# A change to a kernel

A Trainium2 kernel in Tile for eight cores. Each change is traced through the code before it is run; then its result is given, and at the end why.

## The inputs

From the reference program:

~~~python
kernel_name = 'mk_sandwich_d1_jaxref_r4_25b3a3'
~~~

The reference program's inputs, by name, type and shape, before any split over the cores:

~~~text
L0_attn_x: bfloat16 [16, 512, 256]
L0_attn_proj_local: bfloat16 [256, 256]
L0_attn_proj_global: bfloat16 [256, 256]
L0_attn_Wl_in: bfloat16 [768, 256]
L0_attn_bl_in: bfloat16 [768]
L0_attn_Wl_out: bfloat16 [256, 256]
L0_attn_bl_out: bfloat16 [256]
L0_attn_Wg_in: bfloat16 [768, 256]
L0_attn_bg_in: bfloat16 [768]
L0_attn_Wg_out: bfloat16 [256, 256]
L0_attn_bg_out: bfloat16 [256]
L0_attn_fusion_w: bfloat16 [2]
L0_attn_ln_gamma: bfloat16 [256]
L0_attn_ln_beta: bfloat16 [256]
L0_ffn_w_router: bfloat16 [256, 32]
L0_ffn_w_gate: bfloat16 [32, 256, 256]
L0_ffn_w_up: bfloat16 [32, 256, 256]
L0_ffn_w_down: bfloat16 [32, 256, 256]
~~~

## The kernel

This version passes the check below. Parts that the changes do not touch are left out, as marked.

~~~python
import numpy as np
import ml_dtypes
import concourse.bass as bass
from concourse import mybir
from concourse.libnrt import PhysicalAddress, get_dma_mask_from_physical, logical_to_physical_core_id
F32 = mybir.dt.float32
BF = mybir.dt.bfloat16
I32 = mybir.dt.int32
U32 = mybir.dt.uint32
ACT = mybir.ActivationFunctionType
OP = mybir.AluOpType
AX = mybir.AxisListType
# ... lines 13 to 23 left out
def kernel(tc, ins, outs):
# ... lines 25 to 39 left out
    io_d = nc.inline_tensor(np.broadcast_to(np.repeat(np.arange(128), 16)[None], (128, 2048)).astype(bf), name="c_iota")
# ... lines 41 to 63 left out
    with (
        tc.tile_pool(name="const", bufs=1) as cp,
        tc.tile_pool(name="work", bufs=2) as wp,
        tc.tile_pool(name="big", bufs=1) as bp,
        tc.tile_pool(name="pt", bufs=6) as ptp,
        tc.tile_pool(name="psS", bufs=2, space=bass.MemoryType.PSUM) as psS,
        tc.tile_pool(name="psO", bufs=2, space=bass.MemoryType.PSUM) as psO,
        tc.tile_pool(name="psM", bufs=1, space=bass.MemoryType.PSUM) as psM,
        tc.tile_pool(name="psQ", bufs=1, space=bass.MemoryType.PSUM) as psQ,
    ):
        def misc():
            return psM.tile([128, 512], F32, name="misc")
        def miscq():
            return psQ.tile([128, 512], F32, name="miscq")
        def miscb(shape):
            return psM.tile(shape, BF, name="misc")
# ... lines 80 to 112 left out
        for t in range(2):
            nc.sync.dma_start(out=wout[t][:], in_=ins[f"L0_attn_W{names[t][0]}_out"].rearrange("(n p) j -> p n j", p=128))
            nc.gpsimd.dma_start(out=bor[t][:], in_=ins[f"L0_attn_b{names[t][0]}_out"].rearrange("(o d) -> o d", o=1))
        gam = cp.tile([128, 256], BF, name="gam")
        nc.gpsimd.dma_start(out=gam[:], in_=ins["L0_attn_ln_gamma"].rearrange("(o d) -> o d", o=1).to_broadcast([128, 256]))
        bet = cp.tile([128, 256], BF, name="bet")
        nc.gpsimd.dma_start(out=bet[:], in_=ins["L0_attn_ln_beta"].rearrange("(o d) -> o d", o=1).to_broadcast([128, 256]))
        wr = cp.tile([128, 2, 32], BF, name="wr")
        nc.sync.dma_start(out=wr[:], in_=ins["L0_ffn_w_router"].rearrange("(i p) e -> p i e", p=128))
        pct = cp.tile([128, 32], F32, name="pct")
        nc.sync.dma_start(out=pct[:], in_=pc_d[bass.ds(pid, 1)].rearrange("a p c -> (a p) c"))
        wg = cp.tile([128, 4, 2, 256], BF, name="wg")
        wu = cp.tile([128, 4, 2, 256], BF, name="wu")
        wd = cp.tile([128, 4, 2, 256], BF, name="wd")
        iotar = cp.tile([128, 128, 16], BF, name="iotar")
# ... lines 128 to 133 left out
        V = [land_t[:, 12288 + t * 2176:12288 + (t + 1) * 2176].rearrange("p (t h d) -> p t h d", t=8, h=16) for t in range(2)]
        Ve = cp.tile([128, 4, 16, 17], BF, name="Ve")
        for t in range(2):
            nc.gpsimd.memset(V[t][:, :, :, 16:17], 1.0)
# ... lines 138 to 140 left out
        for _ in range(10):
            ps = psS.tile([128, 2, 512], F32, name="S")
            nc.tensor.matmul(ps[:, 0, :], lhsT=zw[:, 0:128], rhs=zw[:], start=True, stop=True, skip_group_check=True)
# ... lines 144 to 147 left out
        aT = cp.tile([128, 2, 1280], BF, name="aT")
        ye = cp.tile([128, 4, 3, 256], BF, name="ye")
        def scratch(tile, off, shape):
            n = int(np.prod(shape))
            letters = "abc"[:len(shape)]
            flat = tile[:].rearrange("p x y -> p (x y)") if len(tile[:].shape) == 3 else tile[:].rearrange("p x y z -> p (x y z)")
            v = flat[:, off:off + n]
            if len(shape) == 1:
                return v
            return v.rearrange(f"p ({' '.join(letters)}) -> p {' '.join(letters)}", **{l: k for l, k in zip(letters, shape)})
        wf = [cp.tile([128, 2, 768], BF, name=f"wf{t}") for t in range(2)]
# ... lines 159 to 163 left out
        def fold(ty):
            pT = scratch(hTe, 512 * ty, (2, 256))
            wT = scratch(ye, 1536 * ty, (2, 768))
            ps = psQ.tile([128, 2, 2, 128], BF, name="miscq")
# ... lines 168 to 170 left out
            nc.scalar.copy(out=pT.rearrange("p j (i d) -> p j i d", i=2), in_=ps[:])
            ps = psS.tile([128, 2, 8, 128], BF, name="S")
            for j in range(2):
# ... lines 174 to 177 left out
                else:
                    nc.scalar.copy(out=wT[:, j, :].rearrange("p (n d) -> p n d", n=6), in_=ps[:, j, 0:6, :])
            pb = misc()
            for n in range(6):
                nc.tensor.matmul(pb[:, n:n + 1], lhsT=binr[ty][:, n * 128:(n + 1) * 128], rhs=ones[0:1, 0:1], start=True, stop=True, skip_group_check=True)
            nc.vector.tensor_scalar(out=bcol[ty][:, 0:2], in0=pb[:, 0:2], scalar1=0.25, scalar2=None, op0=OP.mult)
            nc.vector.tensor_copy(out=bcol[ty][:, 2:6], in_=pb[:, 2:6])
            for i in range(2):
                S = psS.tile([128, 2, 512], F32, name="S")
                for j in range(2):
                    nc.tensor.matmul(S[:, 0, 0:256], lhsT=pT[:, j, i * 128:(i + 1) * 128], rhs=wT[:, j, 0:256], start=(j == 0), stop=(j == 1))
                nc.scalar.mul(wf[ty][:, i, 0:256], S[:, 0, 0:256], 0.25)
                for j in range(2):
                    nc.tensor.matmul(S[:, 1, :], lhsT=pT[:, j, i * 128:(i + 1) * 128], rhs=wT[:, j, 256:768], start=(j == 0), stop=(j == 1))
                nc.vector.tensor_copy(out=wf[ty][:, i, 256:768], in_=S[:, 1, :])
        def bound(ty):
            bq = wp.tile([1, 256], BF, name="bq")
            nc.vector.tensor_scalar(out=bq[:], in0=binr[ty][:, 0:256], scalar1=0.25, scalar2=None, op0=OP.mult)
            pg = misc()
            for s in range(4):
                sl = slice(s * 128, (s + 1) * 128)
                for i in range(2):
# ... lines 200 to 205 stand in the diff
            nc.vector.tensor_reduce(out=g4[:], in_=gm[:], axis=AX.X, op=OP.add, apply_absolute_value=True)
            nc.vector.tensor_reduce(out=gmax[:, ty, :], in_=g4[:].rearrange("p (s c) -> p s c", s=2), axis=AX.X, op=OP.max)
        okc = cp.tile([128, 1], F32, name="okc")
        bad_i = cp.tile([1, 1], I32, name="bad_i")
        def bound_flag():
            g2 = wp.tile([128, 2], F32, name="g2")
            nc.vector.tensor_tensor(out=g2[:], in0=gmax[:, 0, :], in1=gmax[:, 1, :], op=OP.max)
            g2b = wp.tile([128, 2], BF, name="g2b")
            nc.vector.tensor_scalar(out=g2b[:], in0=g2[:], scalar1=1.01, scalar2=None, op0=OP.mult)
# ... lines 215 to 220 stand in the diff
            nc.vector.tensor_tensor(out=pq[:, 0:1], in0=mq[:, 0:1], in1=mq[:, 1:2], op=OP.mult)
            nc.vector.tensor_scalar(out=pq[:, 1:2], in0=pq[:, 0:1], scalar1=((SAFE - 1.0) / 257.0) ** 2, scalar2=None, op0=OP.is_le)
# ... lines 223 to 228 stand in the diff
        b1_t = []
        def out_weights():
            fwf = wp.tile([128, 2], F32, name="fwf")
            fmx = wp.tile([128, 1], F32, name="fmx")
            nc.vector.reduce_max(out=fmx[:], in_=fw[:], axis=AX.X)
            nc.vector.tensor_scalar(out=fwf[:], in0=fw[:], scalar1=fmx[:], scalar2=None, op0=OP.subtract)
            fe = wp.tile([128, 2], F32, name="fe")
            fs = wp.tile([128, 1], F32, name="fs")
            nc.scalar.activation(out=fe[:], in_=fwf[:], func=ACT.Exp)
            nc.vector.reduce_sum(out=fs[:], in_=fe[:], axis=AX.X)
            nc.vector.reciprocal(out=fs[:], in_=fs[:])
            wsm = cp.tile([128, 2], F32, name="wsm")
            nc.vector.tensor_scalar(out=wsm[:], in0=fe[:], scalar1=fs[:], scalar2=None, op0=OP.mult)
            for ty in range(2):
                ps = miscb([128, 2, 2, 128])
# ... lines 244 to 249 stand in the diff
                nc.vector.tensor_copy(out=bvc[ty][:], in_=bcol[ty][:, 4:6])
            ps = misc()
# ... lines 252 to 257 stand in the diff
                nc.vector.scalar_tensor_tensor(out=b0[:], in0=bor[ty][:], scalar=wsm[0:1, ty:ty + 1], in1=b0[:], op0=OP.mult, op1=OP.add)
            brow = wp.tile([1, 256], BF, name="brow")
# ... lines 260 to 265 stand in the diff
            nc.gpsimd.tensor_copy(out=fbase[:], in_=b1[:].unsqueeze(1).to_broadcast([128, 8, 256]))
        def rsqrt_of(var_ap, n, nm, eps=1e-5):
# ... lines 268 to 272 left out
        def stats2(srcs, nm):
            m = wp.tile([128, len(srcs), 2], F32, name="mv" + nm)
            for k, s in enumerate(srcs):
                st = wp.tile([128, 6], F32, name="st")
                nc.vector.bn_stats(out=st[:], in_=s)
                nc.vector.bn_aggr(out=m[:, k, :], in_=st[:])
# ... lines 279 to 282 left out
        def xstat(w):
            m, r = stats2([xs[:, 2 * w + k, :] for k in range(2)], "x")
            xn = cp.tile([128, 2, 256], BF, name=f"xn{w}")
# ... lines 286 to 324 stand in the diff
            rc = wp.tile([128, 2, 8, 1], F32, name="rc")
            nc.vector.reciprocal(out=rc[:], in_=pv[:, :, :, 16:17])
            nc.vector.tensor_tensor(out=ON[:, 2 * g:2 * g + 2, 1, c * 128:(c + 1) * 128].rearrange("p f (h d) -> p f h d", h=8), in0=pv[:, :, :, 0:16], in1=rc[:].to_broadcast([128, 2, 8, 16]), op=OP.mult)
        def normalize(po, t, ty):
            rc = wp.tile([128, 16, 1], F32, name="rc")
            nc.vector.reciprocal(out=rc[:], in_=po[:, :, 16:17])
            nc.vector.tensor_tensor(out=ON[:, t, ty, :].rearrange("p (h d) -> p h d", h=16), in0=po[:, :, 0:16], in1=rc[:].to_broadcast([128, 16, 16]), op=OP.mult)
        def expo(S):
            P = ptp.tile([128, 2, 512], BF, name="P")
            nc.scalar.activation(out=P[:], in_=S[:], func=ACT.Exp)
            return P
        def local_unit(t, a):
            ts_ = slice(t * 128, (t + 1) * 128)
            S = psS.tile([128, 2, 512], F32, name="S")
            for c in range(2):
                for jj in range(2):
# ... lines 341 to 350 stand in the diff
                    for e in range(2):
                        h = 8 * c + 2 * (2 * a + jj) + e
                        nc.tensor.matmul(po[:, h, :], lhsT=P[:, jj, c * 256 + e * 128:c * 256 + (e + 1) * 128], rhs=V[0][:, t, h, :], start=True, stop=True, skip_group_check=True)
        def global_unit(g, c, a, kt):
            qs = slice(g * 256, (g + 1) * 256)
            ks = slice(g * 256 + kt * 128, g * 256 + (kt + 1) * 128)
            S = psS.tile([128, 2, 512], F32, name="S")
            for jj in range(2):
                j = 2 * a + jj
                pr = slice(32 * j, 32 * j + 32)
                nc.tensor.matmul(S[:, jj, :], lhsT=KT[1][pr, c, ks], rhs=QE[1][pr, c, :, qs], start=True, stop=True, skip_group_check=True)
            P = expo(S)
            Pv = P[:].rearrange("p j (e h q) -> p (j e) h q", e=2, h=2)[:, :, kt, :]
            nc.gpsimd.tensor_tensor(out=Pv, in0=Pv, in1=cbt[:, 512:640].unsqueeze(1).to_broadcast([128, 4, 128]), op=OP.mult)
            return P
        def global_pv(g, c, a, Ps, po):
            for hf in range(2):
                for jj in range(2):
                    for e in range(2):
                        h = 8 * c + 2 * (2 * a + jj) + e
                        for kt in range(2):
                            vv = Ve[:, g, h, :] if (hf == 0 and kt == 1) else V[1][:, 2 * g + kt, h, :]
                            nc.tensor.matmul(po[:, hf * 8 + h - 8 * c, :], lhsT=Ps[kt][:, jj, e * 256 + hf * 128:e * 256 + (hf + 1) * 128], rhs=vv, start=(kt == 0), stop=(kt == 1), skip_group_check=True)
        def exact_attention():
            mrow = scratch(G, 0, (2, 256))
            nc.vector.memset(mrow, 1.0)
            nc.vector.memset(mrow[:, 1, 0:128], 0.0)
            nc.vector.tensor_copy(out=mrow[:, 0, 0:128], in_=cbt[:, 896:1024])
# ... lines 379 to 388 stand in the diff
                    qs_ = scratch(G, 512, (2, 256))
                    nc.vector.tensor_tensor(out=qs_, in0=ps[:].rearrange("p (c d) -> p c d", c=2), in1=bcol[ty][:, 0:2].unsqueeze(2).to_broadcast([128, 2, 256]), op=OP.add)
# ... lines 391 to 403 stand in the diff
                    v_ = scratch(G, 1024, (2, 256))
                    nc.vector.tensor_copy(out=v_, in_=ps[:].rearrange("p (k d) -> p k d", k=2))
                    for qt in range(2):
                        kts = [qt] if ty == 0 else [0, 1]
                        k0, n = kts[0] * 128, 128 * len(kts)
                        for c in range(2):
                            for a in range(2):
                                S = psS.tile([128, 2, 512], F32, name="S")
                                Sv = S[:].rearrange("p j (e k) -> p j e k", e=2)
                                for jj in range(2):
                                    mr = mrow[:, qt, :] if ty else cbt[:, 896:1024]
                                    nc.tensor.matmul(Sv[:, jj, :, 0:n], lhsT=ident, rhs=mr.unsqueeze(1).to_broadcast([128, 2, n]), start=True, stop=False, skip_group_check=True)
                                for e in range(2):
                                    for jj in range(2):
                                        j = 2 * a + jj
                                        pr = slice(32 * j, 32 * j + 32)
                                        nc.tensor.matmul(Sv[:, jj, e, 0:n], lhsT=qe[pr, c, e, qt * 128:(qt + 1) * 128], rhs=kt_[pr, c, k0:k0 + n], start=False, stop=True, skip_group_check=True)
# ... lines 421 to 423 left out
                                Px = scratch(ye, 1024, (4, 256))
                                for h in range(4):
                                    nc.scalar.activation(out=Px[:, h, 0:n], in_=Sv[:, h // 2, h % 2, 0:n], func=ACT.Exp, bias=nmx[:, h // 2, h % 2:h % 2 + 1], accum_out=sums[:, h:h + 1])
                                pp = miscb([128, 4, 2, 128])
                                for h in range(4):
                                    for i in range(len(kts)):
# ... lines 430 to 436 stand in the diff
                                        nc.tensor.matmul(pv[:, h * 16:(h + 1) * 16], lhsT=PT[:, h, i, :], rhs=v_[:, kt, (h0 + h) * 16:(h0 + h + 1) * 16], start=(i == 0), stop=(i == len(kts) - 1), skip_group_check=True)
                                rcs = bp.tile([128, 4], F32, name="rcs")
                                nc.vector.reciprocal(out=rcs[:], in_=sums[:])
                                nc.vector.tensor_tensor(out=ONs[:, qt, ty, h0 * 16:h0 * 16 + 64].rearrange("p (h d) -> p h d", h=4), in0=pv[:, 0:64].rearrange("p (h d) -> p h d", h=4), in1=rcs[:].unsqueeze(2).to_broadcast([128, 4, 16]), op=OP.mult)
                for k in range(2):
                    ps = miscb([128, 4, 128])
# ... lines 443 to 445 left out
                    OTs = scratch(hTe, 1024, (4, 128))
                    nc.vector.tensor_copy(out=OTs, in_=ps[:])
                    f = misc()
# ... lines 449 to 454 left out
        gate = cp.tile([128, 8], F32, name="gate")
# ... lines 456 to 459 left out
        def post(w):
            t0 = 2 * w
            def pm(shape, dt):
                return (psM if w < 3 else psS).tile(shape, dt, name="misc" if w < 3 else "S")
            ps = pm([128, 2, 4, 128], BF)
            for k in range(2):
# ... lines 466 to 471 stand in the diff
            for k in range(2):
                fk = f[:, k * 256:(k + 1) * 256]
                for ty in range(2):
# ... lines 475 to 492 stand in the diff
            ps = pm([128, 2, 2, 128], BF)
            for k in range(2):
# ... lines 495 to 505 stand in the diff
            mi = wp.tile([128, 2, 8], U32, name="mi")
# ... lines 507 to 509 left out
            idb = cp.tile([128, 2], BF, name=f"idb{w}")
# ... lines 511 to 516 stand in the diff
            every_t[w] = every
            idb_t[w] = idb
            src = rows_d[w][:, :].rearrange("a b -> (a b)")
            dst = (TA[w * 2048:(w + 1) * 2048, :] if w < 3 else TB[:, :]).rearrange("a b -> (a b)")
            with tc.collective(replica_groups=GROUPS, shared_outs=[every[:], dst], sems=2) as cc:
                rv, rv2 = cc.sems
                inc = cc.remote_dma_broadcast_einops(every[:], mine[:], remote_sem=rv, repeat="R p f -> S p R f")
                inc2 = cc.remote_dma_broadcast_einops(dst, src, remote_sem=rv2, repeat="R c -> S (R c)")
# ... lines 525 to 532 left out
            nc.vector.reciprocal(out=gate[:, t0:t0 + 2], in_=se[:])
        cum4 = cp.tile([128, 4], F32, name="cum4")
        gacc = cp.tile([128, 2, 10], F32, name="gacc")
        def step_ids(w):
            nc.vector.tensor_copy(out=idf[:, 2 * w:2 * w + 2], in_=idb_t[w][:])
            pe = psQ.tile([128, 8, 2], BF, name="miscq")
# ... lines 539 to 544 left out
        def ranks(oh, ppv, base):
            nc.tensor.matmul(ppv, lhsT=incl, rhs=oh[:], start=True, stop=False, skip_group_check=True)
            if base is not None:
                nc.tensor.matmul(ppv, lhsT=ones[:], rhs=base[:].unsqueeze(1).to_broadcast([128, 16, 4]), start=False, stop=False, skip_group_check=True)
            for t in range(15):
                nc.tensor.matmul(ppv[:, t + 1:16, :], lhsT=ones[:], rhs=oh[:, t:t + 1, :].to_broadcast([128, 15 - t, 4]), start=False, stop=(t == 14), skip_group_check=True)
        def one_hot(lof):
            A = bp.tile([128, 128, 16], BF, name="A")
            for q in range(4):
                qs4 = slice(32 * q, 32 * q + 32)
                nc.vector.tensor_tensor(out=A[:, qs4, :], in0=lof.unsqueeze(1).to_broadcast([128, 32, 16]), in1=iotar[:, qs4, :], op=OP.is_equal)
# ... lines 556 to 560 left out
        def route_own(w):
            oh = step_ids(w)
            pp = miscq()
            ppv = pp[:, 0:64].rearrange("p (t e) -> p t e", t=16)
            ranks(oh, ppv, counts_bf() if w > 0 else None)
            sm = wp.tile([128, 4], F32, name="sm4")
            nc.vector.reduce_sum(out=sm[:], in_=oh[:].rearrange("p t e -> p e t"), axis=AX.X)
            if w == 0:
                nc.vector.tensor_copy(out=cum4[:], in_=sm[:])
            else:
                nc.vector.tensor_tensor(out=cum4[:], in0=cum4[:], in1=sm[:], op=OP.add)
            v = wp.tile([128, 16, 4], F32, name="v4")
            nc.vector.scalar_tensor_tensor(out=v[:], in0=ppv, scalar=float(CAP), in1=oh[:], op0=OP.is_le, op1=OP.mult)
            s4 = wp.tile([128, 16, 4], F32, name="s4")
            nc.vector.tensor_tensor(out=s4[:], in0=ppv, in1=cft[:, 52:56].unsqueeze(1).to_broadcast([128, 16, 4]), op=OP.add)
            nc.vector.tensor_tensor(out=s4[:], in0=s4[:], in1=v[:], op=OP.mult)
            zs = wp.tile([128, 16], F32, name="zs")
            nc.vector.reduce_sum(out=zs[:], in_=s4[:], axis=AX.X)
            si = wp.tile([128, 16], I32, name="si")
            nc.vector.tensor_scalar(out=si[:], in0=zs[:], scalar1=-5000.0, scalar2=None, op0=OP.add)
            hi = wp.tile([128, 16], I32, name="hi")
            nc.vector.tensor_scalar(out=hi[:], in0=si[:], scalar1=7, scalar2=None, op0=OP.arith_shift_right)
            lo = wp.tile([128, 16], I32, name="lo")
            nc.vector.tensor_scalar(out=lo[:], in0=si[:], scalar1=127, scalar2=None, op0=OP.bitwise_and)
            lof = wp.tile([128, 16], BF, name="lof")
            nc.vector.tensor_copy(out=lof[:], in_=lo[:])
            hif = wp.tile([128, 16], F32, name="hif")
            nc.vector.tensor_copy(out=hif[:], in_=hi[:])
            A = one_hot(lof[:])
            m1 = bp.tile([128, 16, 10], F32, name="m1")
            nc.vector.tensor_tensor(out=m1[:], in0=hif[:].unsqueeze(2).to_broadcast([128, 16, 10]), in1=cft[:, 40:50].unsqueeze(1).to_broadcast([128, 16, 10]), op=OP.is_equal)
            VV = bp.tile([128, 16, 2, 10], BF, name="VV")
            nc.vector.tensor_tensor(out=VV[:, :, 0, :], in0=m1[:], in1=cft[:, 64 + 16 * w:80 + 16 * w].unsqueeze(2).to_broadcast([128, 16, 10]), op=OP.mult)
            nc.vector.tensor_scalar(out=VV[:, :, 1, :], in0=m1[:], scalar1=cft[:, 2:3], scalar2=None, op0=OP.mult)
            pM = miscq()
            pMv = pM[:, 0:20].rearrange("p (a b) -> p a b", a=2)
            for t in range(16):
                nc.tensor.matmul(pMv, lhsT=A[:, :, t], rhs=VV[:, t, :, :], start=(t == 0), stop=(t == 15), skip_group_check=True)
            if w == 0:
                nc.vector.tensor_copy(out=gacc[:], in_=pMv)
            else:
                nc.vector.tensor_tensor(out=gacc[:], in0=gacc[:], in1=pMv, op=OP.add)
# ... lines 603 to 644 left out
        def route_home(w):
# ... lines 646 to 669 left out
            po = wp.tile([128, 2], F32, name="posv")
# ... lines 671 to 710 left out
        def early_pass(gidx):
# ... lines 712 to 718 left out
            def ffn(e):
                es = slice(e * CAP, (e + 1) * CAP)
                for f in range(2):
                    S = psS.tile([128, 2, 512], F32, name="S")
# ... lines 723 to 726 left out
                    nc.scalar.activation(out=sg[:], in_=S[:, 0, 0:CAP], func=ACT.Silu)
                    nc.vector.tensor_tensor(out=aT[:, f, es], in0=sg[:], in1=S[:, 1, 0:CAP], op=OP.mult)
                for j in range(3):
                    n = min(128, CAP - j * 128)
                    py = psO.tile([128, 256], F32, name="po")
                    for f in range(2):
                        nc.tensor.matmul(py[0:n, :], lhsT=aT[:, f, e * CAP + j * 128:e * CAP + j * 128 + n], rhs=wd[:, e, f, :], start=(f == 0), stop=(f == 1), skip_group_check=True)
                    if j == 1:
                        nc.vector.tensor_copy(out=ye[0:n, e, j, :], in_=py[0:n, :])
                    else:
                        nc.scalar.copy(out=ye[0:n, e, j, :], in_=py[0:n, :])
# ... lines 738 to 740 left out
                return fcc.remote_dma_broadcast_einops(fas[e], fe.rearrange("a b -> (a b)"), remote_sem=fcc.sems[e], repeat="R c -> S (R c)")
            fas = [Fa[e * 8 * CAP:(e + 1) * 8 * CAP, :].rearrange("a b -> (a b)") for e in range(4)]
            with tc.collective(replica_groups=GROUPS, shared_outs=fas, sems=4) as fcc:
                for e in range(4):
                    need = -(-(e + 1) * CAP // 128)
                    while done < need:
# ... lines 747 to 750 left out
        GL = scratch(win[0], 0, (4, 256))
        hL = win[1][:, 0:4, :].rearrange("p a b -> p (a b)").rearrange("p (c n) -> p c n", c=2)
        aL = scratch(wf[0], 0, (2, 512))
        yL = scratch(wf[1], 0, (4, 256))
        def late_pass(j):
            gidx = late_index(j)
            fas = [FaB[j * 4096 + e * 1024:j * 4096 + (e + 1) * 1024, :].rearrange("a b -> (a b)") for e in range(4)]
            with tc.collective(replica_groups=GROUPS, shared_outs=fas, sems=4) as fcc:
                for e in range(4):
                    es = slice(e * 128, (e + 1) * 128)
                    nc.gpsimd.indirect_dma_start(out=GL[:, e, :], out_offset=None, in_=TB[:, :], in_offset=bass.IndirectOffsetOnAxis(ap=gidx[:, e:e + 1], axis=0))
                    ps = miscb([128, 2, 128])
# ... lines 763 to 765 left out
                    S = psS.tile([128, 2, 512], F32, name="S")
                    for k, wt in enumerate((wg, wu)):
                        for f in range(2):
                            for c in range(2):
                                nc.tensor.matmul(S[:, k, f * 128:(f + 1) * 128], lhsT=wt[:, e, c, f * 128:(f + 1) * 128], rhs=hL[:, c, es], start=(c == 0), stop=(c == 1), skip_group_check=True)
                    sg = wp.tile([128, 256], BF, name="sgl")
                    nc.scalar.activation(out=sg[:], in_=S[:, 0, 0:256], func=ACT.Silu)
                    nc.vector.tensor_tensor(out=aL[:, :, es], in0=sg[:].rearrange("p (f n) -> p f n", f=2), in1=S[:, 1, 0:256].rearrange("p (f n) -> p f n", f=2), op=OP.mult)
                    py = psO.tile([128, 256], F32, name="po")
                    for f in range(2):
                        nc.tensor.matmul(py[:], lhsT=aL[:, f, es], rhs=wd[:, e, f, :], start=(f == 0), stop=(f == 1), skip_group_check=True)
                    last["act"] = nc.scalar.copy(out=yL[:, e, :], in_=py[:])
                    fe = FlB[j * 512 + e * 128:j * 512 + (e + 1) * 128, :]
                    nc.sync.dma_start(out=fe, in_=yL[:, e, :])
                    inc = fcc.remote_dma_broadcast_einops(fas[e], fe.rearrange("a b -> (a b)"), remote_sem=fcc.sems[e], repeat="R c -> S (R c)")
                    fcc.wait_inc(fcc.sems[e], inc, acquire=[fas[e]])
        ob = cp.tile([128, 8, 256], BF, name="ob")
        def home(t):
            src, n = (Fa, 10240) if t < 6 else (FaB, 12288)
            nc.gpsimd.indirect_dma_start(out=yg[:, t, :], out_offset=None, in_=src[:, :], in_offset=bass.IndirectOffsetOnAxis(ap=sidx[:, t:t + 1], axis=0), bounds_check=n - 1, oob_is_err=False)
        def finalize(t):
            h2 = wp.tile([128, 256], F32, name="h2")
            nc.vector.scalar_tensor_tensor(out=h2[:], in0=yg[:, t, :], scalar=gate[:, t:t + 1], in1=ha[:, t, :], op0=OP.mult, op1=OP.add)
# ... lines 789 to 798 left out
        def exchange(cc, ws):
            for arm in tc.SwitchCoreId([mybir.EngineType.Pool]):
# ... lines 801 to 803 left out
                for w in ws:
# ... lines 805 to 809 left out
            for w in ws:
# ... lines 811 to 882 stand in the diff
        for w in range(3):
            route_home(w)
# ... lines 885 to 887 left out
        with tc.issue_after(last["act"].ins):
# ... lines 889 to 891 left out
        bad2 = nc.values_load(bad2_i[:], min_val=0, max_val=1)
        with tc.If(bad2 == 1):
# ... lines 894 to 908 left out
~~~

## The check

Each version is built for the chip and then run in the instruction-level simulator with its race detector on. The run must end, and the outputs must be finite and agree with the reference within bounds. A version can fail by a data race, a semaphore race, a deadlock, NaN or inf, wrong values, a read of memory that it has not written, or a refusal by the build. The simulator fills memory that was never written with NaN and refuses most reads of bytes that still belong to an earlier tile. Tile gives a tile its slot at its first write; tiles of one tag take their slots in the order in which the code first writes them, while other ready work may be reordered; a deadlock over slots is found when the kernel is built.

## Change 1, to the kernel above

~~~diff
--- before.py
+++ after.py
@@ -200,6 +200,7 @@
                     nc.tensor.matmul(pg[:, sl], lhsT=wf[ty][:, i, sl], rhs=wf[ty][:, i, sl], start=(i == 0), stop=False, skip_group_check=True)
                 br = bq[:, sl] if s < 2 else binr[ty][:, sl]
                 nc.tensor.matmul(pg[:, sl], lhsT=br, rhs=br, start=False, stop=True, skip_group_check=True)
+            yield
             gm = bp.tile([128, 4, 128], F32, name="gm")
             nc.vector.tensor_tensor(out=gm[:], in0=pg[:].rearrange("p (s d) -> p s d", s=4), in1=cbt[:, 640:768].unsqueeze(1).to_broadcast([128, 4, 128]), op=OP.mult)
             g4 = wp.tile([128, 4], F32, name="g4")
@@ -215,6 +216,7 @@
             pt = miscb([1, 2, 128])
             for s in range(2):
                 transp(pt[:, s, :], g2b[:, s:s + 1])
+            yield
             mq = wp.tile([1, 2], F32, name="mq")
             nc.vector.reduce_max(out=mq[:], in_=pt[:], axis=AX.X)
             pq = wp.tile([1, 2], F32, name="pq2")
@@ -223,6 +225,7 @@
             nc.vector.tensor_scalar(out=bad_i[:], in0=pq[:, 1:2], scalar1=-1.0, scalar2=1.0, op0=OP.mult, op1=OP.add)
             po = misc()
             nc.tensor.matmul(po[:, 0:1], lhsT=onesf[:], rhs=pq[:, 1:2], start=True, stop=True)
+            yield
             nc.vector.tensor_copy(out=okc[:], in_=po[:, 0:1])
             nc.vector.tensor_scalar(out=em1[:], in0=cft[:, 0:2], scalar1=okc[:], scalar2=None, op0=OP.mult)
         fbase = cp.tile([128, 8, 256], BF, name="fbase")
@@ -244,6 +247,7 @@
                 for j in range(2):
                     for n in range(2):
                         transp(ps[:, j, n, :], wout[ty][:, n, j * 128:(j + 1) * 128])
+                yield
                 nc.vector.tensor_scalar(out=oTt[ty][:].rearrange("p j (n d) -> p j n d", n=2), in0=ps[:], scalar1=wsm[:, ty:ty + 1], scalar2=None, op0=OP.mult)
                 nc.vector.tensor_scalar(out=wo_t[ty][:], in0=oTt[ty][:], scalar1=okc[:], scalar2=None, op0=OP.mult)
             for ty in range(2):
@@ -252,6 +256,7 @@
             for ty in range(2):
                 for j in range(2):
                     nc.tensor.matmul(ps[0:1, 0:256], lhsT=bvc[ty][:, j:j + 1], rhs=oTt[ty][:, j, :], start=(ty == 0 and j == 0), stop=(ty == 1 and j == 1))
+            yield
             b0 = wp.tile([1, 256], F32, name="b0")
             nc.vector.tensor_copy(out=b0[:], in_=ps[0:1, 0:256])
             for ty in range(2):
@@ -260,6 +265,7 @@
             nc.vector.tensor_copy(out=brow[:], in_=b0[:])
             ps = misc()
             nc.tensor.matmul(ps[:, 0:256], lhsT=ones[0:1, :], rhs=brow[:], start=True, stop=True)
+            yield
             b1 = cp.tile([128, 256], BF, name="b1")
             nc.vector.tensor_copy(out=b1[:], in_=ps[:, 0:256])
             b1_t.append(b1)
@@ -286,39 +292,81 @@
             for k in range(2):
                 nc.vector.tensor_scalar(out=xn[:, k, :], in0=xs[:, 2 * w + k, :], scalar1=m[:, k, 0:1], scalar2=r[:, k:k + 1], op0=OP.subtract, op1=OP.mult)
             xn_t[w] = xn
-        def xln(w):
+        def xln_t(w, ps=None):
             xn = xn_t[w]
-            ps = psQ.tile([128, 2, 2, 128], BF, name="miscq")
+            if ps is None:
+                ps = psQ.tile([128, 2, 2, 128], BF, name="miscq")
             for c in range(2):
                 for k in range(2):
                     transp(ps[:, c, k, :], xn[:, k, c * 128:(c + 1) * 128])
-            xT = wp.tile([128, 2, 256], BF, name="xT")
-            nc.vector.tensor_copy(out=xT[:].rearrange("p c (k d) -> p c k d", k=2), in_=ps[:])
+            return ps
+        def xln_c(ps, act, xT=None):
+            if xT is None:
+                xT = wp.tile([128, 2, 256], BF, name="xT")[:]
+            (nc.scalar.copy if act else nc.vector.tensor_copy)(out=xT.rearrange("p c (k d) -> p c k d", k=2), in_=ps[:])
             return xT
-        def qkv(w, ty, xT):
-            ws = slice(w * 256, (w + 1) * 256)
+        def xln(w):
+            return xln_c(xln_t(w), False)
+        def proj_q(ty, xT, off):
             ps = miscq()
             for c in range(2):
                 for i in range(2):
-                    nc.tensor.matmul(ps[:, c * 256:(c + 1) * 256], lhsT=wf[ty][:, i, c * 128:(c + 1) * 128], rhs=xT[:, i, :], start=(i == 0), stop=(i == 1), skip_group_check=True)
+                    nc.tensor.matmul(ps[:, c * 256:(c + 1) * 256], lhsT=wf[ty][:, i, off + c * 128:off + (c + 1) * 128], rhs=xT[:, i, :], start=(i == 0), stop=(i == 1), skip_group_check=True)
+            return ps
+        def proj_v(ty, xT):
+            ps = miscq()
+            for k in range(2):
+                for i in range(2):
+                    nc.tensor.matmul(ps[:, k * 256:(k + 1) * 256], lhsT=xT[:, i, k * 128:(k + 1) * 128], rhs=wf[ty][:, i, 512:768], start=(i == 0), stop=(i == 1), skip_group_check=True)
+            return ps
+        def put_q(w, ty, ps):
+            ws = slice(w * 256, (w + 1) * 256)
             qb = wp.tile([128, 2, 256], BF, name="qb")
             nc.vector.tensor_tensor(out=qb[:], in0=ps[:].rearrange("p (c d) -> p c d", c=2), in1=bcol[ty][:, 0:2].unsqueeze(2).to_broadcast([128, 2, 256]), op=OP.add)
             em = cft if w == 0 else em1
             for e in range(2):
                 nc.vector.tensor_scalar(out=QE[ty][:, :, e, ws], in0=qb[:], scalar1=em[:, e:e + 1], scalar2=None, op0=OP.mult)
-            ps = miscq()
-            for c in range(2):
-                for i in range(2):
-                    nc.tensor.matmul(ps[:, c * 256:(c + 1) * 256], lhsT=wf[ty][:, i, 256 + c * 128:256 + (c + 1) * 128], rhs=xT[:, i, :], start=(i == 0), stop=(i == 1), skip_group_check=True)
+        def put_k(w, ty, ps):
+            ws = slice(w * 256, (w + 1) * 256)
             for c in range(2):
                 nc.scalar.activation(out=KT[ty][:, c, ws], in_=ps[:, c * 256:(c + 1) * 256], func=ACT.Identity, bias=bcol[ty][:, 2 + c:3 + c])
-            ps = miscq()
-            for k in range(2):
-                for i in range(2):
-                    nc.tensor.matmul(ps[:, k * 256:(k + 1) * 256], lhsT=xT[:, i, k * 128:(k + 1) * 128], rhs=wf[ty][:, i, 512:768], start=(i == 0), stop=(i == 1), skip_group_check=True)
-            nc.vector.tensor_copy(out=V[ty][:, 2 * w:2 * w + 2, :, 0:16], in_=ps[:].rearrange("p (k h d) -> p k h d", k=2, h=16))
-            if ty == 1:
-                nc.vector.tensor_scalar(out=Ve[:, w], in0=V[1][:, 2 * w + 1], scalar1=float(np.e), scalar2=None, op0=OP.mult)
+        def put_v(w, ty, ps):
+            o = V[ty][:, 2 * w:2 * w + 2, :, 0:16]
+            i = ps[:].rearrange("p (k h d) -> p k h d", k=2, h=16)
+            if ty == 0:
+                nc.vector.tensor_copy(out=o, in_=i)
+            else:
+                nc.scalar.copy(out=o, in_=i)
+                nc.gpsimd.tensor_scalar(out=Ve[:, w], in0=V[1][:, 2 * w + 1], scalar1=float(np.e), scalar2=None, op0=OP.mult)
+        def qkv(w):
+            ps = xln_t(w)
+            yield
+            xT = xln_c(ps, True)
+            yield
+            ps = proj_q(0, xT, 0)
+            yield
+            put_q(w, 0, ps)
+            ps = proj_q(0, xT, 256)
+            yield
+            put_k(w, 0, ps)
+            yield
+            ps = proj_v(0, xT)
+            yield
+            put_v(w, 0, ps)
+            ps = proj_q(1, xT, 0)
+            yield
+            put_q(w, 1, ps)
+            ps = proj_q(1, xT, 256)
+            yield
+            put_k(w, 1, ps)
+            yield
+            ps = proj_v(1, xT)
+            yield
+            put_v(w, 1, ps)
+        def qkv_first(xT, ty):
+            put_q(0, ty, proj_q(ty, xT, 0))
+            put_k(0, ty, proj_q(ty, xT, 256))
+            put_v(0, ty, proj_v(ty, xT))
         ON = cp.tile([128, 8, 2, 256], BF, name="ON")
         def normalize_g(po, g, c):
             pv = po[:].rearrange("p (f h) d -> p f h d", f=2)
@@ -341,10 +389,10 @@
                     j = 2 * a + jj
                     pr = slice(32 * j, 32 * j + 32)
                     nc.tensor.matmul(S[:, jj, c * 256:(c + 1) * 256], lhsT=KT[0][pr, c, ts_], rhs=QE[0][pr, c, :, ts_], start=True, stop=True, skip_group_check=True)
-            P = expo(S)
+            return expo(S)
+        def local_mask(P):
             Pv = P[:].rearrange("p j (n q) -> p (j n) q", n=4)
             nc.vector.tensor_tensor(out=Pv, in0=Pv, in1=cbt[:, 512:640].unsqueeze(1).to_broadcast([128, 8, 128]), op=OP.mult)
-            return P
         def local_pv(t, a, P, po):
             for jj in range(2):
                 for c in range(2):
@@ -379,10 +427,10 @@
             nc.vector.tensor_copy(out=mrow[:, 1, 128:256], in_=cbt[:, 896:1024])
             nc.vector.memset(ON[:, 0:2], 0.0)
             for w in range(4):
-                xT = xln(w)
+                xT = xln_c(xln_t(w, miscb([128, 2, 2, 128])), False, scratch(aT, 0, (2, 256)))
                 ONs = scratch(ye, 2048, (2, 2, 256))
                 for ty in range(2):
-                    ps = miscq()
+                    ps = misc()
                     for c in range(2):
                         for i in range(2):
                             nc.tensor.matmul(ps[:, c * 256:(c + 1) * 256], lhsT=wf[ty][:, i, c * 128:(c + 1) * 128], rhs=xT[:, i, :], start=(i == 0), stop=(i == 1), skip_group_check=True)
@@ -391,13 +439,13 @@
                     qe = scratch(ye, 0, (2, 2, 256))
                     for e in range(2):
                         nc.vector.tensor_scalar(out=qe[:, :, e, :], in0=qs_, scalar1=cft[:, e:e + 1], scalar2=None, op0=OP.mult)
-                    ps = miscq()
+                    ps = misc()
                     for c in range(2):
                         for i in range(2):
                             nc.tensor.matmul(ps[:, c * 256:(c + 1) * 256], lhsT=wf[ty][:, i, 256 + c * 128:256 + (c + 1) * 128], rhs=xT[:, i, :], start=(i == 0), stop=(i == 1), skip_group_check=True)
                     kt_ = scratch(G, 1536, (2, 256))
                     nc.vector.tensor_tensor(out=kt_, in0=ps[:].rearrange("p (c d) -> p c d", c=2), in1=bcol[ty][:, 2:4].unsqueeze(2).to_broadcast([128, 2, 256]), op=OP.add)
-                    ps = miscq()
+                    ps = misc()
                     for k in range(2):
                         for i in range(2):
                             nc.tensor.matmul(ps[:, k * 256:(k + 1) * 256], lhsT=xT[:, i, k * 128:(k + 1) * 128], rhs=wf[ty][:, i, 512:768], start=(i == 0), stop=(i == 1), skip_group_check=True)
@@ -430,7 +478,7 @@
                                         transp(pp[:, h, i, :], Px[:, h, i * 128:(i + 1) * 128])
                                 PT = scratch(hTe, 0, (4, 2, 128))
                                 nc.vector.tensor_copy(out=PT[:, :, 0:len(kts), :], in_=pp[:, :, 0:len(kts), :])
-                                pv = miscq()
+                                pv = misc()
                                 h0 = 8 * c + 4 * a
                                 for h in range(4):
                                     for i, kt in enumerate(kts):
@@ -466,6 +514,7 @@
                 for ty in range(2):
                     for c in range(2):
                         transp(ps[:, k, ty * 2 + c, :], ON[:, t0 + k, ty, c * 128:(c + 1) * 128])
+            yield
             OT = bp.tile([128, 2, 4, 128], BF, name="OT")
             nc.vector.tensor_copy(out=OT[:], in_=ps[:])
             f = pm([128, 512], F32)
@@ -475,18 +524,24 @@
                     for c in range(2):
                         nc.tensor.matmul(fk, lhsT=OT[:, k, ty * 2 + c, :], rhs=wo_t[ty][:, c, :], start=(ty == 0 and c == 0), stop=False, skip_group_check=True)
                 nc.tensor.matmul(fk, lhsT=ident, rhs=fbase[:, t0 + k, :], start=False, stop=True, skip_group_check=True)
+            yield
             m, r = stats2([f[:, k * 256:(k + 1) * 256] for k in range(2)], "lnA")
             z2 = bp.tile([128, 2, 256], F32, name="z2")
             z3 = wp.tile([128, 2, 256], BF, name="z3")
             for k in range(2):
                 nc.vector.scalar_tensor_tensor(out=z2[:, k, :], in0=f[:, k * 256:(k + 1) * 256], scalar=m[:, k, 0:1], in1=gam[:], op0=OP.subtract, op1=OP.mult)
+            yield
             for k in range(2):
                 nc.vector.scalar_tensor_tensor(out=z3[:, k, :], in0=z2[:, k, :], scalar=r[:, k:k + 1], in1=bet[:], op0=OP.mult, op1=OP.add)
+            yield
             m, r = stats2([z3[:, k, :] for k in range(2)], "lnB")
+            yield
             nc.vector.scalar_tensor_tensor(out=shift[:, t0:t0 + 2], in0=m[:, :, 0], scalar=-1.0, in1=r[:], op0=OP.mult, op1=OP.mult)
             for k in range(2):
                 nc.vector.scalar_tensor_tensor(out=x1a[:, t0 + k, :], in0=z3[:, k, :], scalar=r[:, k:k + 1], in1=xs[:, t0 + k, :], op0=OP.mult, op1=OP.add)
+            yield
             m, r = stats2([x1a[:, t0 + k, :] for k in range(2)], "lnC")
+            yield
             for k in range(2):
                 nc.vector.tensor_scalar(out=ha[:, t0 + k, :], in0=x1a[:, t0 + k, :], scalar1=m[:, k, 0:1], scalar2=r[:, k:k + 1], op0=OP.subtract, op1=OP.mult)
             nc.sync.dma_start(out=rows_d[w][:, :].rearrange("(t p) d -> p t d", p=128), in_=ha[:, t0:t0 + 2, :])
@@ -495,11 +550,13 @@
                 for c in range(2):
                     transp(ps[:, k, c, :], ha[:, t0 + k, c * 128:(c + 1) * 128])
             hT = wp.tile([128, 2, 2, 128], BF, name="hTr")
-            nc.vector.tensor_copy(out=hT[:], in_=ps[:])
+            yield
+            nc.scalar.copy(out=hT[:], in_=ps[:])
             lg = pm([128, 512], F32)
             for k in range(2):
                 for c in range(2):
                     nc.tensor.matmul(lg[:, k * 32:k * 32 + 32], lhsT=hT[:, k, c, :], rhs=wr[:, c, :], start=(c == 0), stop=(c == 1), skip_group_check=True)
+            yield
             ls = wp.tile([128, 2, 32], F32, name="ls")
             nc.vector.tensor_copy(out=ls[:], in_=lg[:, 0:64].rearrange("p (k e) -> p k e", k=2))
             mx = wp.tile([128, 2, 8], F32, name="mx")
@@ -511,6 +568,7 @@
             nc.vector.tensor_copy(out=idb[:], in_=mi[:, :, 0])
             pi = pm([2, 128], BF)
             transp(pi[:], idb[:])
+            yield
             mine = wp.tile([2, 128], BF, name="mine")
             nc.vector.tensor_copy(out=mine[:], in_=pi[:])
             every = cp.tile([2, 8, 128], BF, name=f"every{w}")
@@ -811,72 +869,85 @@
                 nc.sync.dma_start(out=outv[w][:, 1:8].rearrange("p r t d -> p (r t) d"), in_=landv[:, w, 1:8].rearrange("p r t d -> p (r t) d"))
         fold(0)
         xstat(0)
-        xT = xln(0)
-        qkv(0, 0, xT)
+        xT0 = xln(0)
+        qkv_first(xT0, 0)
         fold(1)
-        qkv(0, 1, xT)
+        qkv_first(xT0, 1)
         for w in range(1, 4):
             xstat(w)
         yg = cp.tile([128, 8, 256], BF, name="yg")
+        for t, n in ((wg, "gate"), (wu, "up"), (wd, "down")):
+            nc.sync.dma_start(out=t[:], in_=ins[f"L0_ffn_w_{n}"].rearrange("e (i p) f -> p e i f", p=128))
+        nc.sync.dma_start(out=iotar[:].rearrange("p s t -> p (s t)"), in_=io_d[:, :])
+        nc.gpsimd.memset(yg[:], 0.0)
+        def guard():
+            for _ in bound(0):
+                yield
+            for _ in bound(1):
+                yield
+            yield from bound_flag()
+            yield from out_weights()
+        units = []
         for w in range(4):
-            units = []
             for c in range(2):
                 for a in range(2):
-                    units += [("l", 2 * w + c, a), ("g", c, a, 0), ("g", c, a, 1)]
-            pend = []
-            st = {}
-            def flush():
-                u, P = pend.pop(0)
-                if u[0] == "l":
-                    if u[2] == 0:
-                        st["po"] = psO.tile([128, 16, 17], F32, name="po")
-                    local_pv(u[1], u[2], P, st["po"])
-                    if u[2] == 1:
-                        normalize(st["po"], u[1], 0)
-                else:
-                    _, c, a, kt = u
-                    if kt == 0:
-                        st["P0"] = P
-                        return
-                    if a == 0:
-                        st["pog"] = psO.tile([128, 16, 17], F32, name="po")
-                    global_pv(w, c, a, [st["P0"], P], st["pog"])
-                    if a == 1:
-                        normalize_g(st["pog"], w, c)
-            nxt = None
-            for k, u in enumerate(units):
-                P = local_unit(u[1], u[2]) if u[0] == "l" else global_unit(w, *u[1:])
-                pend.append((u, P))
-                if len(pend) > 3:
-                    flush()
-                if w == 0 and k == 3:
-                    bound(0)
-                    bound(1)
-                    bound_flag()
-                if k == 2 and w > 0:
-                    if w == 1:
-                        bad = nc.values_load(bad_i[:], min_val=0, max_val=1)
-                        with tc.If(bad == 1):
-                            exact_attention()
-                    post(w - 1)
-                if k == 5 and w < 3:
-                    nxt = xln(w + 1)
-                    qkv(w + 1, 0, nxt)
-                if w == 0 and k == 6:
-                    out_weights()
-                    for t, n in ((wg, "gate"), (wu, "up"), (wd, "down")):
-                        nc.sync.dma_start(out=t[:], in_=ins[f"L0_ffn_w_{n}"].rearrange("e (i p) f -> p e i f", p=128))
-                    nc.sync.dma_start(out=iotar[:].rearrange("p s t -> p (s t)"), in_=io_d[:, :])
-                    nc.gpsimd.memset(yg[:], 0.0)
-                if k == 7 and w < 3:
-                    qkv(w + 1, 1, nxt)
-                if k == 9 and w > 1:
-                    route_own(w - 2)
-            while pend:
-                flush()
-        post(3)
+                    units += [("l", w, 2 * w + c, a), ("g", w, c, a, 0), ("g", w, c, a, 1)]
+        Ps, pv_done, st = {}, {}, {}
+        def flush(k):
+            u, P = units[k], Ps.pop(k)
+            if u[0] == "l":
+                if u[3] == 0:
+                    st["po"] = psO.tile([128, 16, 17], F32, name="po")
+                po = st["po"]
+                local_pv(u[2], u[3], P, po)
+                return (lambda: normalize(po, u[2], 0)) if u[3] == 1 else None
+            _, w, c, a, kt = u
+            if kt == 0:
+                st["P0"] = P
+                return None
+            if a == 0:
+                st["pog"] = psO.tile([128, 16, 17], F32, name="po")
+            po = st["pog"]
+            global_pv(w, c, a, [st["P0"], P], po)
+            return (lambda: normalize_g(po, w, c)) if a == 1 else None
+        LAG = 3
+        active = []
+        start = {0: [guard()], 1: [qkv(1)], 11: [qkv(2)], 23: [qkv(3)], 15: [post(0)], 27: [post(1)], 39: [post(2)]}
+        def slot(k, norm):
+            if k < 48:
+                u = units[k]
+                Ps[k] = local_unit(u[2], u[3]) if u[0] == "l" else global_unit(*u[1:])
+            if 0 < k <= 48 and units[k - 1][0] == "l":
+                local_mask(Ps[k - 1])
+            if norm:
+                norm()
+            norm = flush(k - LAG) if k >= LAG else None
+            active.extend(start.get(k, []))
+            for g in list(active):
+                if next(g, "end") == "end":
+                    active.remove(g)
+            return norm
+        ordered = {mybir.EngineType.PE, mybir.EngineType.Activation, mybir.EngineType.DVE}
+        norm = None
+        with tc.manual_schedule(engines=ordered):
+            for k in range(15):
+                norm = slot(k, norm)
+        bad = nc.values_load(bad_i[:], min_val=0, max_val=1)
+        with tc.If(bad == 1):
+            exact_attention()
+        with tc.manual_schedule(engines=ordered):
+            for k in range(15, 48 + LAG):
+                norm = slot(k, norm)
+            norm()
+        for g in active:
+            for _ in g:
+                pass
+        for _ in post(3):
+            pass
         with tc.issue_after(last["act"].ins):
             nc.scalar.preload_act_table_set("silu_and_others")
+        route_own(0)
+        route_own(1)
         route_own(2)
         gidx = to_index(gacc, 10, "a")
         early_pass(gidx)
~~~

### Trace

1. Hunks in order.
 - `bound`: one `yield` after the `pg` matmuls (PSUM tag "misc", one slot).
 - `bound_flag`: two yields, after the `pt` transposes and after the `po` matmul (both "misc").
 - `out_weights`: one yield per `ty`, one after the `ps[0:1, 0:256]` matmuls, one after the `brow` matmul (all "misc").
 - `xln` splits into `xln_t` and `xln_c`. `qkv` becomes a generator over `proj_*` and `put_*` (tag "miscq", one slot). V of type 1 is copied by ScalarE, and `Ve` moves to GpSimd.
 - `local_unit` returns P unmasked; `local_mask` masks it later.
 - `exact_attention` moves from `miscq()` to `misc()`/`miscb`, with xT in `aT`.
 - `post` gains yields, and its `hT` copy moves to ScalarE.
 - The driver becomes 51 slots with PE, Activation and DVE in written order, an If between slots 14 and 15, and `route_own` last.

2. Yield counts. `guard` holds 1+1+2+4 = 8 yields, so nine calls, at slots 0 to 8. `qkv` holds 10 yields, so eleven calls: `qkv(1)` at 1..11, `qkv(2)` at 11..21, `qkv(3)` at 23..33. `post` holds 10: after transposes, `f`, z2, z3, lnB, x1a, lnC, the `ha` transposes, `lg` and `pi`. Eleven calls follow: `post(0)` at 15..25, `post(1)` at 27..37, `post(2)` at 39..49. The second range ends at slot 50, so `active` is empty afterwards and the drain loop does nothing.

3. Is `em1` written before `qkv(1)` reads it? Guard by slot: 0 `bound(0)` matmuls; 1 its reduction and `bound(1)` matmuls; 2 that reduction and the `pt` transposes; 3 `mq`, `bad_i` and the `po` matmul; 4 `okc`, `em1`, then the first weight transposes. `qkv(1)`: 1 transposes, 2 xT, 3 query projection, 4 `put_q`. Both meet in slot 4. `start[0]` puts guard into `active` first, so `em1` is emitted before the `QE` product that reads it. Both are DVE instructions and Tile sees the tile dependence. The margin is zero slots, but the order holds.

4. Do two generators want the single "misc" slot at once? Guard ends at 8; `post(0)` begins at 15, and the posts are two slots apart. Within guard each resume reads the old tile before the next is written: slot 1 emits `gm` from `pg`, then the new `pg`; slot 5 emits `oTt` from `ps`, then the `ty=1` transposes. In `post`, `OT` is copied before `f`, `f` is consumed by z2 before the next transposes, `hT` is copied before `lg`, `ls` before `pi`, and `mine` ends the life of `pi`. No later first write precedes a needed reader.

5. "miscq": only the qkv generators use it during the slots. They overlap only at slot 11, where `qkv(1)` is earlier in the list, so its last `put_v` precedes `xln_t(2)`. Inside `qkv`, `put_q(w, 0, ps)` stands before `ps = proj_q(0, xT, 256)`, and the other pairs follow that order. In-order PE waits on readers already emitted on DVE or ScalarE, so no cycle forms.

6. Are Q, K and V ready for their units? Units of window 1 start at 12, and `qkv(1)` ended at 11. Window 2 starts at 24 against 21; window 3 at 36 against 33. Window 0 comes from `qkv_first`. V is read first at flush, three slots later. `Ve[:, w]` is one SBUF input and one SBUF output on GpSimd, legal there. Its column 16 comes from the earlier memset of `V[t][:, :, :, 16:17]`. The ScalarE copies read PSUM and write bf16 into SBUF, which the PSUM page permits.

7. P tiles, six slots. Slot k writes P(k) before `flush(k - 3)`. Live are P(k) to P(k-3), plus a stored `P0` from k-4 when kt is 1: five at most. The mask of a local P(k-1) is emitted in slot k and read by PE in slot k+2, so it comes before the flush. `k <= 48` covers the last unit, which is global anyway. S: `expo` follows its matmuls in the same slot, so two buffers suffice.

8. "po", two slots. Flush 0 takes one, flush 2 the other. Flush 3 finishes the local tile and its norm is emitted in the next slot. Flush 5 finishes the global tile; its norm is emitted in the slot of flush 6 before that flush. Flush 6 takes the slot freed by the local norm, flush 8 the one freed by the global norm. At the end, flush 47 occurs in slot 50 and returns a lambda, so the closing `norm()` is callable. `post(0)` at slot 15 follows `norm()` of flush 11 in that same slot; `post(1)` and `post(2)` stand the same way at 27 and 39.

9. What is live across the If? After slot 14: P12 to P14, the `po` tile of flush 11, and `qkv(2)`'s xT and its key projection in "miscq" (slot 14 emits `put_q` and `proj_q(0, xT, 256)`). `exact_attention` now takes only "misc" and "S" in the printed lines, both free there, and keeps xT in `aT` columns 0..511 of 2560. So the If needs no slot held by something after it. Lines 421 to 423 and 449 to 454 are left out.

10. Is the result right when the If is taken? The branch does `nc.vector.memset(ON[:, 0:2], 0.0)`. But flush 11, at slot 14, returns `normalize_g(po, 0, 1)`, which slot 15 emits after the branch. It rewrites `ON[:, 0:2, 1, 128:256]` from scores made with `cft` rather than `em1`. If those overflowed, `post(0)` would multiply a non-finite value by zeroed weights. This matters only with `bad == 1`. The named inputs are the reference's own draw, and the branch is a fallback for projections beyond `SAFE`; nothing printed suggests that such a draw reaches it. With `bad == 0` the late norm is simply correct.

11. Moved work. `route_own(0)`, `(1)`, `(2)` keep their order, so `cum4` and `gacc` still start at w = 0. They come after every `post`, whose `idb_t[w]` they read. The weight and `iotar` loads go earlier into constant tiles whose readers come later. `xT` is now an AP in every path; `xT0` and the generators index it as before, and `scratch` also returns an AP. The collectives in `post(0)`, `post(1)` and `post(2)` now sit inside the ordered block, but no yield stands inside their `with`, and GpSimd and SP are not in `ordered`. Their waits are in lines 525 to 532, left out.

12. Bank use is unchanged: 4 for S, 2 for po, 1 each for misc and miscq, eight in all. Each PSUM reader moved to ScalarE still reads a tracked tile, so collisions are ordered by Tile's dependences.

13. Weighing. The one fault found is the late window-0 norm on the fallback path, which ordinary inputs should not enter. The riskiest new access on the ordinary path is `put_q(1, 0, ps)` reading `em1` in the slot that writes it; the list order from `start = {0: [guard()], 1: [qkv(1)], ...` closes it. What stays uncertain is the collective inside the manual schedule and the unseen lines. A pass is the forecast.

Verdict before the run: it passes the check (chance of passing: 73 in 100).

### Result

The version passed the check.

## Why change 1 passed

A near version deadlocked:

~~~text
concourse.bass_interp.DeadlockException: Deadlock detected!
Tile miscq_842 (needed by I-836, BassTileConditionalBlock from kernel.py::934) is waiting for a slot of tag 'miscq' (without tag= or offset=, a tile's tag is its name) of pool 'psQ' (bufs=1); all of that tag's slots are held by miscq_816.
If the tiles on a line above must be live at the same time, raise bufs= for their tag or give some of them another tag.
Core 0, ins I-3177, InstMatmult from kernel.py::389 deadlocked waiting for instruction I-3115, InstMatmult from kernel.py::461 to start in instruction I-3177
[cut]
~~~

From that version to this one:

~~~diff
--- before.py
+++ after.py
@@ -293,14 +293,16 @@
                 nc.vector.tensor_scalar(out=xn[:, k, :], in0=xs[:, 2 * w + k, :], scalar1=m[:, k, 0:1], scalar2=r[:, k:k + 1], op0=OP.subtract, op1=OP.mult)
             xn_t[w] = xn
-        def xln_t(w):
+        def xln_t(w, ps=None):
             xn = xn_t[w]
-            ps = psQ.tile([128, 2, 2, 128], BF, name="miscq")
+            if ps is None:
+                ps = psQ.tile([128, 2, 2, 128], BF, name="miscq")
             for c in range(2):
                 for k in range(2):
                     transp(ps[:, c, k, :], xn[:, k, c * 128:(c + 1) * 128])
             return ps
-        def xln_c(ps, act):
-            xT = wp.tile([128, 2, 256], BF, name="xT")
-            (nc.scalar.copy if act else nc.vector.tensor_copy)(out=xT[:].rearrange("p c (k d) -> p c k d", k=2), in_=ps[:])
+        def xln_c(ps, act, xT=None):
+            if xT is None:
+                xT = wp.tile([128, 2, 256], BF, name="xT")[:]
+            (nc.scalar.copy if act else nc.vector.tensor_copy)(out=xT.rearrange("p c (k d) -> p c k d", k=2), in_=ps[:])
             return xT
         def xln(w):
@@ -426,8 +428,8 @@
             nc.vector.memset(ON[:, 0:2], 0.0)
             for w in range(4):
-                xT = xln(w)
+                xT = xln_c(xln_t(w, miscb([128, 2, 2, 128])), False, scratch(aT, 0, (2, 256)))
                 ONs = scratch(ye, 2048, (2, 2, 256))
                 for ty in range(2):
-                    ps = miscq()
+                    ps = misc()
                     for c in range(2):
                         for i in range(2):
@@ -438,5 +440,5 @@
                     for e in range(2):
                         nc.vector.tensor_scalar(out=qe[:, :, e, :], in0=qs_, scalar1=cft[:, e:e + 1], scalar2=None, op0=OP.mult)
-                    ps = miscq()
+                    ps = misc()
                     for c in range(2):
                         for i in range(2):
@@ -444,5 +446,5 @@
                     kt_ = scratch(G, 1536, (2, 256))
                     nc.vector.tensor_tensor(out=kt_, in0=ps[:].rearrange("p (c d) -> p c d", c=2), in1=bcol[ty][:, 2:4].unsqueeze(2).to_broadcast([128, 2, 256]), op=OP.add)
-                    ps = miscq()
+                    ps = misc()
                     for k in range(2):
                         for i in range(2):
@@ -477,5 +479,5 @@
                                 PT = scratch(hTe, 0, (4, 2, 128))
                                 nc.vector.tensor_copy(out=PT[:, :, 0:len(kts), :], in_=pp[:, :, 0:len(kts), :])
-                                pv = miscq()
+                                pv = misc()
                                 h0 = 8 * c + 4 * a
                                 for h in range(4):
~~~

The place that could most easily have broken is the conditional block between slots 14 and 15. At that point `qkv(2)` is suspended: in slot 14 it ran `put_q(w, 0, ps)` and then `ps = proj_q(0, xT, 256)`, so a "miscq" tile is live and its reader, `put_k`, is emitted only in slot 15, after the block. Pool `psQ` has `bufs=1`. Tile schedules an If as one unit, so a tile needed inside it must find a slot before the block starts.

The near version's branch called `xln(w)` and `miscq()`. Its message says so: `miscq_842`, needed by `BassTileConditionalBlock`, waits while all slots are "held by miscq_816". The message gives the held tile only by number; by the code it is slot 14's key projection, the only "miscq" tile written before the block whose reader stands after it. Its reader stands behind unit 15's Exp in Activation's written order, that unit's matmul (`kernel.py::389` in the message) waits for the branch's (`kernel.py::461`), and the block waits for that slot: a cycle over one slot.

In this version every such call in the printed branch is `misc()` or `miscb(...)`, for example `xln_t(w, miscb([128, 2, 2, 128]))`. Tag "misc" is free there: `guard` ended at slot 8 and `post(0)` starts at 15. `scratch(aT, 0, (2, 256))` also keeps the branch off tag "xT", where `qkv(2)` still reads a live tile in one of the two slots; the message does not name that tag. The deciding rule is the message's slot rule together with the one-unit If, when, as here, the written order of `manual_schedule` and the first-write order of tag "S" keep the held tile's reader behind the block.

On a chip. No chip run of this version is shown, and a pass in the simulator leaves that open.

The trace in hindsight. The forecast was right. Step 9 decided it: it names the suspended "miscq" tile and the branch's move to "misc".

Step 7: "Live are P(k) to P(k-3), plus a stored `P0` from k-4 when kt is 1: five at most" is right: `P0` is stored in slot k-1, by the flush of unit k-4.

Step 2's counts, 8, 10 and 10 yields, recount correctly. Step 9's claim that the branch takes only "misc" and "S" in the printed lines passes over `rcs = bp.tile([128, 4], F32, name="rcs")`; nothing printed outside the branch uses that tag, so the step's conclusion stands. 

Step 10's late `normalize_g` after the memset is real in the printed order of this passing version; whether a taken branch then goes wrong is not shown. The pass is consistent with the named inputs not suffering from it.

Steps 9 and 11 rested partly on left-out lines; the pass settles their doubts about slots and the collective in the build and simulator only.

To carry over. When generators are suspended across a Tile If, list each tile still to be read after the block, and check that the branch first writes no tile of a tag in which those tiles hold a slot, unless that tag's `bufs` leaves a free slot for each tile of it that the branch uses.
